# A change to a kernel

A Trainium2 kernel in Tile for eight cores. Each change is traced through the code before it is run; then its result is given, and at the end why.

## The inputs

From the reference program:

~~~python
kernel_name = 'mk_seq_preln_d1_jaxref_r4_00af31'
~~~

The reference program's inputs, by name, type and shape, before any split over the cores:

~~~text
L0_attn_x: bfloat16 [4, 2048, 256]
L0_attn_Wq: bfloat16 [256, 256]
L0_attn_bq: bfloat16 [256]
L0_attn_Wk: bfloat16 [256, 256]
L0_attn_bk: bfloat16 [256]
L0_attn_Wv: bfloat16 [256, 256]
L0_attn_bv: bfloat16 [256]
L0_attn_Wo: bfloat16 [256, 256]
L0_attn_bo: bfloat16 [256]
L0_ffn_W_r: bfloat16 [256, 256]
L0_ffn_W_k: bfloat16 [256, 256]
L0_ffn_W_v: bfloat16 [256, 256]
L0_ffn_mu_r: bfloat16 [256]
L0_ffn_mu_k: bfloat16 [256]
~~~

## The kernel

This version passes the check below.

~~~python
import contextlib
import numpy as np
import concourse.bass as bass
from concourse import mybir
from concourse.masks import make_identity
F32 = mybir.dt.float32
BF16 = mybir.dt.bfloat16
ACT = mybir.ActivationFunctionType
ALU = mybir.AluOpType
AX = mybir.AxisListType
E = 256
H = 16
N = 2048
NQ = 128
NT = 8
NB = 16
HORDER = (0, 2, 4, 6, 1, 3, 5, 7, 8, 10, 12, 14, 9, 11, 13, 15)
STAND_IN = 52.0
def input_shard_spec():
    return {"L0_attn_x": (("core_a", "core_b"), None, None)}
def kernel(tc, ins, outs):
    nc = tc.nc
    x = ins["L0_attn_x"]
    out = outs[0]
    pid = nc.sync.partition_id()
    half = nc.sync.snap(pid % 2)
    own = nc.sync.snap((pid % 2) * 1024)
    pe_half = nc.tensor.snap((nc.tensor.partition_id() % 2) * 128)
    halo = nc.sync.snap(2047 - (pid % 2) * 1024)
    with contextlib.ExitStack() as st:
        cst = st.enter_context(tc.tile_pool(name="cst", bufs=1))
        wk = st.enter_context(tc.tile_pool(name="wk", bufs=2))
        ps_s = st.enter_context(tc.psum_pool(name="ps_s", bufs=2))
        ps_a = st.enter_context(tc.psum_pool(name="ps_a", bufs=1))
        ps_m = st.enter_context(tc.psum_pool(name="ps_m", bufs=1))
        nc.scalar.preload_act_table(ACT.Exp)
        x_sb = cst.tile([128, NB, E], BF16, name="x_sb")
        xq = cst.tile([128, NT, E], BF16, name="xq")
        wnat = {}
        for w in ("L0_attn_Wk", "L0_attn_Wq", "L0_attn_Wv", "L0_attn_Wo", "L0_ffn_W_r", "L0_ffn_W_k", "L0_ffn_W_v"):
            wnat[w] = cst.tile([128, 2, E], BF16, name="n_" + w)
        def load_w(eng, w):
            eng.dma_start(out=wnat[w][:], in_=ins[w][:, :].rearrange("(o p) f -> p o f", p=128))
        xv = x[0, :, :].rearrange("(h b p) f -> p b h f", h=2, p=128)
        def load_x(b0):
            nc.sync.dma_start(out=x_sb[:, b0:b0 + 2, :], in_=xv[:, b0 // 2, :, :])
        def load_xh(b0, nb, h):
            nc.sync.dma_start(out=x_sb[:, b0:b0 + nb, :].rearrange("p (b h) f -> p b h f", h=2)[:, :, h, :],
                              in_=xv[:, b0 // 2:(b0 + nb) // 2, h, :])
        ident = cst.tile([128, 128], BF16, name="ident")
        make_identity(nc, ident[:])
        zt = cst.tile([128, 512], BF16, name="zt")
        nc.vector.memset(zt[:], 0.0)
        load_x(0)
        load_x(2)
        load_w(nc.scalar, "L0_attn_Wk")
        load_w(nc.scalar, "L0_attn_Wq")
        cols = cst.tile([128, 3, 2], BF16, name="cols")
        def load_col(k, vn):
            nc.gpsimd.dma_start(out=cols[:, k, :], in_=ins[vn][:].rearrange("(c p) -> p c", p=128),
                                allow_slow_non_contiguous=True)
        mhalf = cst.tile([128, 4], F32, name="mhalf")
        nc.gpsimd.memset(mhalf[:], -0.5)
        v_aug = cst.tile([128, NB, H, 17], BF16, name="v_aug")
        nc.gpsimd.memset(v_aug[:, :, :, 16:17], 1.0)
        load_col(0, "L0_attn_bq")
        chan = np.arange(128)
        par = (chan // 16) % 2
        hm = np.zeros((128, 8), np.float32)
        hm[chan, chan // 16] = 1.0
        ptab = nc.inline_tensor(np.concatenate([np.stack([1 - par, par], 1), hm], 1).astype(np.float32),
                                name="ptab")
        pm = cst.tile([128, 10], F32, name="pm")
        hmask = pm[:, 2:10]
        load_x(4)
        load_x(6)
        nc.sync.dma_start(out=pm[:], in_=ptab[:, :])
        load_w(nc.scalar, "L0_attn_Wv")
        bv_bc = cst.tile([128, E], BF16, name="bv_bc")
        bo_bc = cst.tile([128, E], BF16, name="bo_bc")
        nc.sync.dma_start(out=bv_bc[:], in_=ins["L0_attn_bv"][:].partition_broadcast(128))
        load_xh(8, 8, 0)
        load_xh(8, 8, 1)
        nc.sync.dma_start(out=xq[:], in_=x[0, bass.ds(own, 1024), :].rearrange("(b p) f -> p b f", p=128))
        hx = cst.tile([1, E], BF16, name="hx")
        nc.sync.dma_start(out=hx[:], in_=x[0, bass.ds(halo, 1), :])
        for w in ("L0_attn_Wo", "L0_ffn_W_r", "L0_ffn_W_k", "L0_ffn_W_v"):
            load_w(nc.sync, w)
        nc.sync.dma_start(out=bo_bc[:], in_=ins["L0_attn_bo"][:].partition_broadcast(128))
        table = nc.inline_tensor(np.array([[0.0], [1.0]], np.float32), name="half_table")
        halff = cst.tile([1, 1], F32, name="halff")
        nc.sync.dma_start(out=halff[:], in_=table[bass.ds(half, 1), :])
        wq = cst.tile([128, 2, 2, 2, 128], BF16, name="wq")
        nc.vector.memset(wq[:], 0.0)
        ones = cst.tile([128, 1], BF16, name="ones")
        rec_all = cst.tile([128, NT, H], F32, name="rec_all")
        rec_h = cst.tile([H, 1], F32, name="rec_h")
        yT = cst.tile([128, 2, NT * NQ + 1], BF16, name="yT")
        NP = 4
        pbuf = [cst.tile([128, 3 * 512], BF16, name=f"pbuf{i}") for i in range(NP)]
        bias_q = cst.tile([128, 2, 2], F32, name="bias_q")
        mu = cst.tile([128, 2, 2], F32, name="mu")
        mu1 = cst.tile([128, 2, 2], F32, name="mu1")
        xb = cst.tile([128, NT, E], F32, name="xb")
        wkT = cst.tile([128, 2, E], BF16, name="wkT")
        wvT = cst.tile([128, 2, E], BF16, name="wvT")
        woT = cst.tile([128, 2, E], BF16, name="woT")
        wrA = cst.tile([128, 2, E], BF16, name="wrA")
        wrB = cst.tile([128, 2, E], BF16, name="wrB")
        wkA = cst.tile([128, 2, E], BF16, name="wkA")
        wkB = cst.tile([128, 2, E], BF16, name="wkB")
        wv2 = cst.tile([128, 2, E], BF16, name="wv2")
        def wt_psum(w, bank):
            for ih in range(2):
                for oh in range(2):
                    nc.tensor.transpose(bank[:, ih * 256 + oh * 128: ih * 256 + oh * 128 + 128],
                                        wnat[w][:, oh, ih * 128:(ih + 1) * 128], ident[:])
            return bank[:, 0:512].rearrange("p (i o) -> p i o", i=2)
        def mbank(dt):
            n = 512 if dt == F32 else 1024
            return ps_m.tile([128, n], dt, name="m", tag="m")
        def warm(dst, k):
            for _ in range(k):
                nc.tensor.matmul(dst, lhsT=zt[:, 0:128], rhs=zt[:, 0:dst.shape[-1]], start=True, stop=True)
        def bn(src, npart=128, cnt=[0]):
            cnt[0] += 1
            bs = wk.tile([128, 6], F32, name="bs", tag="bs", bufs=8)
            nc.vector.bn_stats(out=bs[:npart], in_=src)
            return bs
        def rstd(var, n, npart, rs):
            ve = wk.tile([128, 4], F32, name="ve", tag="ve", bufs=4)
            nc.vector.tensor_scalar(out=ve[:npart, :n], in0=var, scalar1=1e-5, scalar2=None, op0=ALU.add)
            nc.gpsimd.tensor_tensor(out=rs, in0=ve[:npart, :n], in1=mhalf[:npart, :n], op=ALU.pow)
        def ln_apply(dst, src, mean, rs):
            nc.vector.tensor_scalar(out=dst, in0=src, scalar1=mean, scalar2=rs, op0=ALU.subtract, op1=ALU.mult)
        kT = cst.tile([128, 2, N], BF16, name="kT")
        qT = cst.tile([128, 2, 2, NT * NQ], BF16, name="qT")
        xnT = cst.tile([128, 2, N], BF16, name="xnT")
        xn_all = cst.tile([128, NB, E], BF16, name="xn_all")
        mv_all = cst.tile([128, NB, 2], F32, name="mv_all")
        rs_all = cst.tile([128, NB], F32, name="rs_all")
        nmr = cst.tile([128, NB], F32, name="nmr")
        bst = {}
        def stats(b):
            bst[b] = bn(x_sb[:, b, :])
        def aggr(b):
            nc.vector.bn_aggr(out=mv_all[:, b, :], in_=bst[b][:])
        def blk_rstd(b0, n):
            rstd(mv_all[:, b0:b0 + n, 1], n, 128, rs_all[:, b0:b0 + n])
        def v_apply(b):
            ln_apply(xn_all[:, b, :], x_sb[:, b, :], mv_all[:, b, 0:1], rs_all[:, b:b + 1])
        def blk_nmr(b0, n):
            sl = slice(b0, b0 + n)
            nc.vector.scalar_tensor_tensor(out=nmr[:, sl], in0=mv_all[:, sl, 0], scalar=-1.0, in1=rs_all[:, sl],
                                           op0=ALU.mult, op1=ALU.mult)
        def p_apply(b):
            nc.gpsimd.tensor_scalar(out=xn_all[:, b, :], in0=x_sb[:, b, :], scalar1=rs_all[:, b:b + 1],
                                    scalar2=nmr[:, b:b + 1], op0=ALU.mult, op1=ALU.add)
        def blk_tr(b0, n, bank, eng="dve"):
            for b in range(n):
                for i in range(2):
                    nc.tensor.transpose(bank[:, i * n * 128 + b * 128: i * n * 128 + b * 128 + 128],
                                        xn_all[:, b0 + b, i * 128:(i + 1) * 128], ident[:])
            dst = xnT[:, :, b0 * 128:(b0 + n) * 128]
            src = bank[:, 0:2 * n * 128].rearrange("p (i c) -> p i c", i=2)
            if eng == "act":
                nc.scalar.copy(dst, src)
            else:
                nc.vector.tensor_copy(dst, src)
        def half_k(G, b0, n, bank, eng="dve"):
            nc_ = n * 128
            for i in range(2):
                nc.tensor.matmul(bank[:, 0:nc_], lhsT=wkT[:, i, G * 128:(G + 1) * 128],
                                 rhs=xnT[:, i, b0 * 128:b0 * 128 + nc_], start=(i == 0), stop=(i == 1))
            dst = kT[:, G, b0 * 128:b0 * 128 + nc_]
            if eng == "act":
                nc.scalar.copy(dst, bank[:, 0:nc_])
            elif eng == "both":
                nc.scalar.copy(dst[:, 0:nc_ // 2], bank[:, 0:nc_ // 2])
                nc.vector.tensor_copy(dst[:, nc_ // 2:], bank[:, nc_ // 2:nc_])
            else:
                nc.vector.tensor_copy(dst, bank[:, 0:nc_])
        def quad_k(qd, G, bank):
            half_k(G, 4 * qd, 4, bank)
        def pair_v(kb, bank):
            for u in range(2):
                for i in range(2):
                    nc.tensor.matmul(bank[:, u * 256:(u + 1) * 256],
                                     lhsT=xnT[:, i, (kb + u) * 128:(kb + u + 1) * 128],
                                     rhs=wvT[:, i, :], start=(i == 0), stop=(i == 1))
            nc.vector.tensor_tensor(
                out=v_aug[:, kb:kb + 2, :, 0:16],
                in0=bank[:, 0:512].rearrange("p (u h d) -> p u h d", u=2, h=H),
                in1=bv_bc[:, :].rearrange("p (h d) -> p h d", h=H).unsqueeze(1).to_broadcast([128, 2, H, 16]),
                op=ALU.add)
        def q_mm(t, e, G, dst):
            for i in range(2):
                nc.tensor.matmul(dst, lhsT=wq[:, i, e, G, :], rhs=xnT[:, i, bass.ds(pe_half + 2 * t * NQ, NQ)],
                                 start=(i == 0), stop=(i == 1))
        def q_proj(t, e, bq):
            for G in range(2):
                q_mm(t, e, G, bq[:, G * NQ:(G + 1) * NQ])
            nc.vector.tensor_tensor(
                out=qT[:, e, :, t * NQ:(t + 1) * NQ], in0=bq[:, 0:2 * NQ].rearrange("p (g c) -> p g c", g=2),
                in1=bias_q[:, e, :].unsqueeze(2).to_broadcast([128, 2, NQ]), op=ALU.add)
        units = [(t, kq, h) for t in range(NT) for kq in range(4) for h in HORDER]
        chunks = [units[i:i + 3] for i in range(0, len(units), 3)]
        NC = len(chunks)
        acc = {}
        stile = {}
        def emit_s(n):
            ch = chunks[n]
            s = stile[n] = ps_s.tile([128, 3, 512], F32, name="s", tag="s")
            for i in range(4):
                for u, (t, kq, h) in enumerate(ch):
                    G, j, e = h // 8, (h % 8) // 2, h % 2
                    kb = 4 * kq + i
                    nc.tensor.matmul(s[:, u, i * NQ:(i + 1) * NQ],
                                     lhsT=kT[32 * j:32 * j + 32, G, kb * 128:(kb + 1) * 128],
                                     rhs=qT[32 * j:32 * j + 32, e, G, t * NQ:(t + 1) * NQ],
                                     start=True, stop=True)
        def emit_exp(n):
            p_ = pbuf[n % NP]
            nu = len(chunks[n])
            nc.scalar.activation(out=p_[:, 0:nu * 512], in_=stile[n][:, 0:nu, :].rearrange("p u c -> p (u c)"),
                                 func=ACT.Exp, bias=-STAND_IN)
        def emit_pv(n, extra):
            p_ = pbuf[n % NP]
            done = []
            for u, (t, kq, h) in enumerate(chunks[n]):
                first = kq == 0 and h == HORDER[0]
                last = kq == 3 and h == HORDER[-1]
                if first:
                    acc[t] = ps_a.tile([128, 512], F32, name="acc", tag="acc")
                for i in range(4):
                    o = (u * 4 + i) * NQ
                    nc.tensor.matmul(acc[t][:, h * 17:(h + 1) * 17], lhsT=p_[:, o:o + 128],
                                     rhs=v_aug[:, 4 * kq + i, h, :], start=first and i == 0, stop=last and i == 3,
                                     skip_group_check=True)
                if kq == 3 and h == HORDER[7]:
                    normalise(t, 0)
                if last:
                    normalise(t, 1)
                    done.append(t)
            if not done:
                for _ in range(extra):
                    nc.tensor.matmul(acc[t][:, 272:512], lhsT=zt[:, 0:128], rhs=zt[:, 0:240], start=False, stop=False,
                                     skip_group_check=True)
            return done
        hs_ = {}
        def normalise(t, G):
            a3 = acc[t][:, 136 * G:136 * G + 136].rearrange("p (h c) -> p h c", h=8)
            rec = rec_all[:, t, 8 * G:8 * G + 8]
            nc.vector.reciprocal(rec, a3[:, :, 16])
            hs = hs_[t, G] = wk.tile([128, 128], BF16, name=f"hs{G}", tag=f"hs{G}")
            nc.vector.tensor_tensor(out=hs[:].rearrange("p (h d) -> p h d", h=8), in0=a3[:, :, 0:16],
                                    in1=rec.unsqueeze(2).to_broadcast([128, 8, 16]), op=ALU.mult)
        def post(t):
            T = {}
            c0 = t * NQ + 1
            def s1(bt=None):
                bt = bt or mbank(BF16)
                hT = T["hT"] = wk.tile([128, 2, NQ], BF16, name="hT", tag="hT")
                for i in range(2):
                    nc.tensor.transpose(bt[:, i * 128:i * 128 + NQ], hs_[t, i][:], ident[:])
                nc.vector.tensor_copy(hT[:], bt[:, 0:256].rearrange("p (i c) -> p i c", i=2))
            def s2():
                bo, hT = mbank(F32), T["hT"]
                for i in range(2):
                    nc.tensor.matmul(bo[:, 0:256], lhsT=hT[:, i, :], rhs=woT[:, i, :], start=(i == 0), stop=(i == 1))
                x1 = T["x1"] = wk.tile([128, E], F32, name="x1", tag="x1", bufs=3)
                nc.vector.tensor_tensor(out=x1[:], in0=bo[:, 0:256], in1=xb[:, t, :], op=ALU.add)
                bs = bn(x1[:])
                mv = T["mv"] = wk.tile([128, 2], F32, name="mv2", tag="mv2")
                rs = T["rs"] = wk.tile([128, 1], F32, name="rs2", tag="rs2")
                nc.vector.bn_aggr(out=mv[:], in_=bs[:])
                rstd(mv[:, 1:2], 1, 128, rs[:])
            def s3():
                y = T["y"] = wk.tile([128, E], BF16, name="y", tag="y")
                ln_apply(y[:], T["x1"][:], T["mv"][:, 0:1], T["rs"][:, 0:1])
            def s4():
                bt, y = mbank(BF16), T["y"]
                for i in range(2):
                    nc.tensor.transpose(bt[:, i * 128:i * 128 + NQ], y[:, i * 128:(i + 1) * 128], ident[:])
                nc.vector.tensor_copy(yT[:, :, c0:c0 + NQ], bt[:, 0:256].rearrange("p (i c) -> p i c", i=2))
            def s5(o):
                bk = mbank(F32)
                for q, (wA, sh) in enumerate(((wkB, 0), (wkA, 1))):
                    for i in range(2):
                        nc.tensor.matmul(bk[:, 0:NQ], lhsT=wA[:, i, o * 128:(o + 1) * 128],
                                         rhs=yT[:, i, c0 - 1 + sh:c0 - 1 + sh + NQ],
                                         start=(q == 0 and i == 0), stop=(q == 1 and i == 1))
                if o == 0:
                    T["ka"] = wk.tile([128, 2, NQ], BF16, name="ka", tag="ka")
                u_ = wk.tile([128, NQ], F32, name="u_", tag="u_")
                nc.vector.tensor_scalar(out=u_[:], in0=bk[:, 0:NQ], scalar1=0.0, scalar2=None, op0=ALU.max)
                nc.vector.tensor_tensor(out=T["ka"][:, o, :], in0=u_[:], in1=u_[:], op=ALU.mult)
            def s6(q):
                if q == 0:
                    T["br"] = mbank(F32)
                wA, sh = ((wrB, 0), (wrA, 1))[q]
                for i in range(2):
                    nc.tensor.matmul(T["br"][:, 0:256], lhsT=yT[:, i, c0 - 1 + sh:c0 - 1 + sh + NQ], rhs=wA[:, i, :],
                                     start=(q == 0 and i == 0), stop=(q == 1 and i == 1))
            def s7():
                th = T["th"] = wk.tile([128, E], F32, name="th", tag="th")
                nc.scalar.activation(out=th[:], in_=T["br"][:, 0:256], func=ACT.Tanh, scale=0.5)
            def s8():
                bv, ka = mbank(F32), T["ka"]
                for o in range(2):
                    nc.tensor.matmul(bv[:, 0:256], lhsT=ka[:, o, :], rhs=wv2[:, o, :], start=(o == 0), stop=(o == 1))
                mm = wk.tile([128, E], F32, name="mm", tag="mm")
                nc.vector.scalar_tensor_tensor(out=mm[:], in0=T["th"][:], scalar=1.0, in1=bv[:, 0:256],
                                               op0=ALU.add, op1=ALU.mult)
                ob = T["ob"] = cst.tile([128, E], BF16, name=f"ob{t}")
                nc.vector.tensor_tensor(out=ob[:], in0=mm[:], in1=T["x1"][:], op=ALU.add)
            def s9():
                ob = T["ob"]
                ev = cst.tile([128, 8, E], BF16, name=f"ev{t}")
                with tc.collective(replica_groups=[list(range(8))], shared_outs=[ev[:]], sems=1) as cc:
                    (recv,) = cc.sems
                    inc = cc.remote_dma_broadcast_einops(ev[:], ob[:], remote_sem=recv, repeat="R p f -> S p R f")
                    cc.wait_inc(recv, inc, acquire=[ev[:]])
                ov = out[:, :, :].rearrange("b n f -> (b n) f").rearrange("(r n) f -> n r f", r=8)
                nc.sync.dma_start(out=ov[t * NQ:(t + 1) * NQ], in_=ev[:])
            d = 7 if t == 0 else 0
            return [(1, s1), (2, s2), (4, s3), (5, s4), (8 + d, lambda: s5(0)), (9 + d, lambda: s5(1)), (10 + d, lambda: s6(0)),
                    (11 + d, lambda: s6(1)), (12 + d, s7), (13 + d, s8), (14 + d, s9)]
        X = {}
        def h_q():
            b = mbank(F32)
            for G in range(2):
                for e in range(2):
                    for i in range(2):
                        nc.tensor.matmul(b[:, G:G + 1], lhsT=wq[:, i, e, G, :], rhs=xnT[:, i, N - 1:N],
                                         start=(e == 0 and i == 0), stop=(e == 1 and i == 1))
            qh = wk.tile([128, 2], F32, name="qh", tag="qh", bufs=1)
            nc.vector.scalar_tensor_tensor(out=qh[:], in0=cols[:, 0, :], scalar=4.0, in1=b[:, 0:2], op0=ALU.mult, op1=ALU.add)
            X["qd"] = wk.tile([128, 2, 8], BF16, name="qd", tag="qd", bufs=1)
            for G in range(2):
                nc.vector.tensor_scalar(out=X["qd"][:, G, :], in0=hmask, scalar1=qh[:, G:G + 1],
                                        scalar2=None, op0=ALU.mult)
        def h_s(part):
            if part == 0:
                X["s"] = mbank(F32)
            b = X["s"]
            for kb in range(8 * part, 8 * part + 8):
                for G in range(2):
                    nc.tensor.matmul(b[:, kb * 16 + G * 8:kb * 16 + G * 8 + 8], lhsT=kT[:, G, kb * 128:(kb + 1) * 128],
                                     rhs=X["qd"][:, G, :], start=True, stop=True)
        def h_exp():
            X["p"] = wk.tile([128, NB, H], BF16, name="ph", tag="ph", bufs=1)
            nc.scalar.activation(out=X["p"][:].rearrange("p k h -> p (k h)"), in_=X["s"][:, 0:256], func=ACT.Exp,
                                 bias=-STAND_IN)
        def h_pv(part):
            if part == 0:
                X["o"] = mbank(F32)
            b = X["o"]
            for kb in range(4 * part, 4 * part + 4):
                nc.tensor.matmul(b[0:H, 0:272], lhsT=X["p"][:, kb, :], rhs=v_aug[:, kb, :, :].rearrange("p h c -> p (h c)"),
                                 start=(kb == 0), stop=(kb == NB - 1))
            if part < 3:
                return
            o3 = b[0:H, 0:272].rearrange("p (h c) -> p h c", h=H)
            dg = wk.tile([H, H], F32, name="dg", tag="dg", bufs=1)
            nc.vector.tensor_tensor(out=dg[:], in0=o3[:, :, 16], in1=ident[0:H, 0:H], op=ALU.mult)
            nc.vector.tensor_reduce(out=rec_h[:], in_=dg[:], axis=AX.X, op=ALU.add)
            nc.vector.reciprocal(rec_h[:], rec_h[:])
            X["h"] = wk.tile([H, H, 16], BF16, name="hh", tag="hh", bufs=1)
            nc.vector.scalar_tensor_tensor(out=X["h"][:], in0=o3[:, :, 0:16], scalar=rec_h[:, 0:1],
                                           in1=ident[0:H, 0:H].unsqueeze(2).to_broadcast([H, H, 16]), op0=ALU.mult, op1=ALU.mult)
        def h_c():
            b = mbank(F32)
            for i in range(2):
                nc.tensor.matmul(b[:, i:i + 1], lhsT=X["h"][:, 8 * i:8 * i + 8, :].rearrange("p h d -> p (h d)"),
                                 rhs=ones[0:H, 0:1], start=True, stop=True)
            X["hc"] = wk.tile([128, 2], BF16, name="hc", tag="hc", bufs=1)
            nc.vector.tensor_copy(X["hc"][:], b[:, 0:2])
        def h_o():
            b = mbank(F32)
            for i in range(2):
                nc.tensor.matmul(b[0:1, 0:256], lhsT=X["hc"][:, i:i + 1], rhs=woT[:, i, :], start=(i == 0), stop=(i == 1))
            x1 = X["x1"] = wk.tile([1, E], F32, name="x1h", tag="x1h", bufs=1)
            nc.vector.tensor_tensor(out=x1[:], in0=b[0:1, 0:256], in1=bo_bc[0:1, :], op=ALU.add)
            nc.vector.tensor_tensor(out=x1[:], in0=x1[:], in1=hx[:], op=ALU.add)
            bs = bn(x1[:], 1)
            mv = X["mv"] = wk.tile([1, 2], F32, name="mvh", tag="mvh", bufs=1)
            rs = X["rs"] = wk.tile([1, 1], F32, name="rsh", tag="rsh", bufs=1)
            nc.vector.bn_aggr(out=mv[:], in_=bs[0:1])
            rstd(mv[:, 1:2], 1, 1, rs[:])
        def h_y():
            y = X["y"] = wk.tile([1, E], BF16, name="yh", tag="yh", bufs=1)
            ln_apply(y[:], X["x1"][:], X["mv"][:, 0:1], X["rs"][:, 0:1])
            X["m"] = wk.tile([1, 1], BF16, name="hf", tag="hf", bufs=1)
            nc.vector.tensor_copy(X["m"][:], halff[:])
        def h_t():
            b = mbank(F32)
            for i in range(2):
                nc.tensor.matmul(b[:, i:i + 1], lhsT=X["y"][:, i * 128:(i + 1) * 128], rhs=X["m"][:], start=True, stop=True)
            nc.vector.tensor_copy(yT[:, :, 0:1], b[:, 0:2].unsqueeze(2))
        ET = mybir.EngineType
        late = {}
        def later(n, f):
            late.setdefault(n, []).append(f)
        def w_late(k):
            a = wt_psum(("L0_attn_Wo", "L0_ffn_W_r", "L0_ffn_W_k", "L0_ffn_W_v")[k], mbank(BF16))
            if k == 0:
                nc.vector.tensor_copy(woT[:], a)
            elif k == 3:
                nc.vector.tensor_scalar(out=wv2[:], in0=a, scalar1=0.5, scalar2=None, op0=ALU.mult)
            else:
                A, B = ((wrA, wrB), (wkA, wkB))[k - 1]
                for i in range(2):
                    nc.vector.tensor_scalar(out=A[:, i, :], in0=a[:, i, :], scalar1=mu[:, k - 1, i:i + 1], scalar2=None, op0=ALU.mult)
                    nc.vector.tensor_scalar(out=B[:, i, :], in0=a[:, i, :], scalar1=mu1[:, k - 1, i:i + 1], scalar2=None, op0=ALU.mult)
        with tc.manual_schedule(engines={ET.PE, ET.Activation, ET.DVE, ET.Pool}):
            wmt = ps_m.tile([128, 512], F32, name="m", tag="m")
            warm(wmt[:], 6)
            for b0 in (0, 2):
                stats(b0)
                stats(b0 + 1)
                aggr(b0)
                aggr(b0 + 1)
                blk_rstd(b0, 2)
            wt = ps_s.tile([128, 3, 1024], BF16, name="wt", tag="s")
            a = wt_psum("L0_attn_Wk", wt[:, 0, :])
            nc.scalar.copy(wkT[:], a)
            a = wt_psum("L0_attn_Wq", wt[:, 1, :])
            for e in range(2):
                nc.scalar.mul(wq[:, :, e, :, :].rearrange("p i G (j e d) -> p i (G j) e d", e=2, d=16)[:, :, :, e, :],
                              a.rearrange("p i (m e d) -> p i m e d", e=2, d=16)[:, :, :, e, :], 4.0)
            warm(wmt[:], 2)
            v_apply(0)
            v_apply(1)
            v_apply(2)
            v_apply(3)
            r0 = ps_s.tile([128, 3, 1024], BF16, name="r0", tag="s")
            blk_tr(0, 2, r0[:, 0, :], "act")
            for e in range(2):
                nc.vector.tensor_scalar(out=bias_q[:, e, :], in0=cols[:, 0, :], scalar1=pm[:, e:e + 1], scalar2=4.0,
                                        op0=ALU.mult, op1=ALU.mult)
            bq = ps_a.tile([128, 512], F32, name="bq", tag="acc")
            q_mm(0, 0, 0, bq[:, 0:NQ])
            q_mm(0, 1, 0, bq[:, 2 * NQ:3 * NQ])
            blk_tr(2, 2, r0[:, 1, :], "dve")
            r1 = ps_s.tile([128, 3, 512], F32, name="r1", tag="s")
            half_k(0, 0, 2, r1[:, 0, :], "act")
            nc.vector.tensor_scalar(out=qT[:, 0, 0, 0:NQ], in0=bq[:, 0:NQ], scalar1=bias_q[:, 0, 0:1], scalar2=None, op0=ALU.add)
            half_k(0, 2, 2, r1[:, 1, :], "both")
            emit_s(0)
            nc.vector.tensor_scalar(out=qT[:, 1, 0, 0:NQ], in0=bq[:, 2 * NQ:3 * NQ], scalar1=bias_q[:, 1, 0:1], scalar2=None,
                                    op0=ALU.add)
            stats(4)
            stats(5)
            def first():
                bq2 = mbank(F32)
                q_mm(0, 0, 1, bq2[:, 0:NQ])
                q_mm(0, 1, 1, bq2[:, NQ:2 * NQ])
                nc.vector.tensor_tensor(out=qT[:, :, 1, 0:NQ], in0=bq2[:, 0:2 * NQ].rearrange("p (e c) -> p e c", e=2),
                                        in1=bias_q[:, :, 1:2].to_broadcast([128, 2, NQ]), op=ALU.add)
                quad_k(0, 1, mbank(F32))
                a = wt_psum("L0_attn_Wv", mbank(BF16))
                nc.vector.tensor_copy(wvT[:], a)
                pair_v(0, mbank(F32))
                pair_v(2, mbank(F32))
                for b in range(6, 8):
                    stats(b)
                for b in range(4, 8):
                    aggr(b)
                blk_rstd(4, 4)
            def st_pair(b):
                for k in range(2):
                    stats(b + k)
                for k in range(2):
                    aggr(b + k)
            def prep(qd):
                b0 = 4 * qd
                blk_nmr(b0, 4)
                for b in range(b0, b0 + 4):
                    p_apply(b)
            def misc_consts():
                nc.gpsimd.memset(ones[:], 1.0)
                nc.vector.tensor_copy(mu[:], cols[:, 1:3, :])
                nc.vector.tensor_scalar(out=mu1[:], in0=mu[:], scalar1=-1.0, scalar2=1.0, op0=ALU.mult, op1=ALU.add)
            def xb_add(t):
                nc.gpsimd.tensor_tensor(out=xb[:, t, :], in0=xq[:, t, :], in1=bo_bc[:], op=ALU.add)
            later(0, first)
            later(1, lambda: prep(1))
            for qd, n0 in ((1, 2), (2, 7), (3, 12)):
                later(n0, lambda qd=qd: blk_tr(4 * qd, 4, mbank(BF16)))
                later(n0 + 1, lambda qd=qd: quad_k(qd, 0, mbank(F32)))
                later(n0 + 2, lambda qd=qd: pair_v(4 * qd, mbank(F32)))
                later(n0 + 3, lambda qd=qd: pair_v(4 * qd + 2, mbank(F32)))
                later(n0 + 4, lambda qd=qd: quad_k(qd, 1, mbank(F32)))
            later(2, lambda: st_pair(8))
            later(3, lambda: st_pair(10))
            later(3, lambda: blk_rstd(8, 4))
            later(5, lambda: prep(2))
            later(6, lambda: st_pair(12))
            later(7, lambda: st_pair(14))
            later(7, lambda: blk_rstd(12, 4))
            later(9, lambda: prep(3))
            later(11, lambda: load_col(1, "L0_ffn_mu_r"))
            later(11, lambda: load_col(2, "L0_ffn_mu_k"))
            later(14, misc_consts)
            for t in range(NT):
                later(15 + t, lambda t=t: xb_add(t))
            for t in range(1, NT):
                b0 = {1: 0, 2: 8}.get(t, (64 * (t - 1)) // 3)
                for e in range(2):
                    later(b0 + 17 + e, lambda t=t, e=e: q_proj(t, e, mbank(F32)))
            for k, n in enumerate((15, 32, 34, 36)):
                later(n, lambda k=k: w_late(k))
            for n, f in ((19, h_q), (20, lambda: h_s(0)), (21, lambda: h_s(1)), (22, h_exp), (28, lambda: h_pv(0)),
                         (29, lambda: h_pv(1)), (30, lambda: h_pv(2)), (31, lambda: h_pv(3)), (32, h_c), (33, h_o),
                         (35, h_y), (36, h_t)):
                later(n, f)
            for n in range(NC + 1):
                if n < NC:
                    emit_exp(n)
                if n + 1 < NC:
                    emit_s(n + 1)
                if n > 0:
                    for t in emit_pv(n - 1, 0):
                        for k, f in post(t):
                            later(n + k, f)
                for f in late.pop(n, []):
                    f()
            for n in sorted(late):
                for f in late[n]:
                    f()
~~~

## The check

Each version is built for the chip and then run in the instruction-level simulator with its race detector on. The run must end, and the outputs must be finite and agree with the reference within bounds. A version can fail by a data race, a semaphore race, a deadlock, NaN or inf, wrong values, a read of memory that it has not written, or a refusal by the build. The simulator fills memory that was never written with NaN and refuses most reads of bytes that still belong to an earlier tile. Tile gives a tile its slot at its first write; tiles of one tag take their slots in the order in which the code first writes them, while other ready work may be reordered; a deadlock over slots is found when the kernel is built.

## Change 1, to the kernel above

~~~diff
--- before.py
+++ after.py
@@ -96,7 +96,7 @@
         rec_all = cst.tile([128, NT, H], F32, name="rec_all")
         rec_h = cst.tile([H, 1], F32, name="rec_h")
         yT = cst.tile([128, 2, NT * NQ + 1], BF16, name="yT")
-        NP = 4
+        NP = 8
         pbuf = [cst.tile([128, 3 * 512], BF16, name=f"pbuf{i}") for i in range(NP)]
         bias_q = cst.tile([128, 2, 2], F32, name="bias_q")
         mu = cst.tile([128, 2, 2], F32, name="mu")
@@ -415,7 +415,8 @@
                     nc.vector.tensor_scalar(out=B[:, i, :], in0=a[:, i, :], scalar1=mu1[:, k - 1, i:i + 1], scalar2=None, op0=ALU.mult)
         with tc.manual_schedule(engines={ET.PE, ET.Activation, ET.DVE, ET.Pool}):
             wmt = ps_m.tile([128, 512], F32, name="m", tag="m")
-            warm(wmt[:], 6)
+            nc.tensor.matmul(wmt[:, 0:128], lhsT=zt[:, 0:128], rhs=zt[:, bass.ds(pe_half, 128)], start=True, stop=True)
+            warm(wmt[:], 5)
             for b0 in (0, 2):
                 stats(b0)
                 stats(b0 + 1)
@@ -429,101 +430,120 @@
             for e in range(2):
                 nc.scalar.mul(wq[:, :, e, :, :].rearrange("p i G (j e d) -> p i (G j) e d", e=2, d=16)[:, :, :, e, :],
                               a.rearrange("p i (m e d) -> p i m e d", e=2, d=16)[:, :, :, e, :], 4.0)
-            warm(wmt[:], 2)
             v_apply(0)
             v_apply(1)
             v_apply(2)
             v_apply(3)
             r0 = ps_s.tile([128, 3, 1024], BF16, name="r0", tag="s")
+            warm(wmt[:], 1)
             blk_tr(0, 2, r0[:, 0, :], "act")
             for e in range(2):
                 nc.vector.tensor_scalar(out=bias_q[:, e, :], in0=cols[:, 0, :], scalar1=pm[:, e:e + 1], scalar2=4.0,
                                         op0=ALU.mult, op1=ALU.mult)
+            stats(4)
+            blk_tr(2, 2, r0[:, 1, :], "dve")
+            r1 = ps_s.tile([128, 3, 512], F32, name="r1", tag="s")
+            half_k(0, 0, 2, r1[:, 0, :], "act")
             bq = ps_a.tile([128, 512], F32, name="bq", tag="acc")
             q_mm(0, 0, 0, bq[:, 0:NQ])
             q_mm(0, 1, 0, bq[:, 2 * NQ:3 * NQ])
-            blk_tr(2, 2, r0[:, 1, :], "dve")
-            r1 = ps_s.tile([128, 3, 512], F32, name="r1", tag="s")
-            half_k(0, 0, 2, r1[:, 0, :], "act")
             nc.vector.tensor_scalar(out=qT[:, 0, 0, 0:NQ], in0=bq[:, 0:NQ], scalar1=bias_q[:, 0, 0:1], scalar2=None, op0=ALU.add)
             half_k(0, 2, 2, r1[:, 1, :], "both")
+            a = wt_psum("L0_attn_Wv", mbank(BF16))
+            nc.scalar.copy(wvT[:], a)
             emit_s(0)
             nc.vector.tensor_scalar(out=qT[:, 1, 0, 0:NQ], in0=bq[:, 2 * NQ:3 * NQ], scalar1=bias_q[:, 1, 0:1], scalar2=None,
                                     op0=ALU.add)
-            stats(4)
             stats(5)
+            stats(6)
+            stats(7)
+            for b in range(4, 8):
+                aggr(b)
+            blk_rstd(4, 4)
+            def abank():
+                return ps_a.tile([128, 512], F32, name="am", tag="acc")
             def first():
-                bq2 = mbank(F32)
+                bq2 = abank()
                 q_mm(0, 0, 1, bq2[:, 0:NQ])
                 q_mm(0, 1, 1, bq2[:, NQ:2 * NQ])
                 nc.vector.tensor_tensor(out=qT[:, :, 1, 0:NQ], in0=bq2[:, 0:2 * NQ].rearrange("p (e c) -> p e c", e=2),
                                         in1=bias_q[:, :, 1:2].to_broadcast([128, 2, NQ]), op=ALU.add)
                 quad_k(0, 1, mbank(F32))
-                a = wt_psum("L0_attn_Wv", mbank(BF16))
-                nc.vector.tensor_copy(wvT[:], a)
-                pair_v(0, mbank(F32))
-                pair_v(2, mbank(F32))
-                for b in range(6, 8):
-                    stats(b)
-                for b in range(4, 8):
-                    aggr(b)
-                blk_rstd(4, 4)
             def st_pair(b):
                 for k in range(2):
                     stats(b + k)
                 for k in range(2):
                     aggr(b + k)
-            def prep(qd):
+            def prep(qd, nv=0):
                 b0 = 4 * qd
                 blk_nmr(b0, 4)
-                for b in range(b0, b0 + 4):
+                for b in range(b0, b0 + 4 - nv):
                     p_apply(b)
+                for b in range(b0 + 4 - nv, b0 + 4):
+                    v_apply(b)
             def misc_consts():
                 nc.gpsimd.memset(ones[:], 1.0)
                 nc.vector.tensor_copy(mu[:], cols[:, 1:3, :])
                 nc.vector.tensor_scalar(out=mu1[:], in0=mu[:], scalar1=-1.0, scalar2=1.0, op0=ALU.mult, op1=ALU.add)
             def xb_add(t):
                 nc.gpsimd.tensor_tensor(out=xb[:, t, :], in0=xq[:, t, :], in1=bo_bc[:], op=ALU.add)
+            def tr4(qd):
+                bank = mbank(BF16)
+                blk_tr(4 * qd, 4, bank)
             later(0, first)
-            later(1, lambda: prep(1))
-            for qd, n0 in ((1, 2), (2, 7), (3, 12)):
-                later(n0, lambda qd=qd: blk_tr(4 * qd, 4, mbank(BF16)))
-                later(n0 + 1, lambda qd=qd: quad_k(qd, 0, mbank(F32)))
-                later(n0 + 2, lambda qd=qd: pair_v(4 * qd, mbank(F32)))
-                later(n0 + 3, lambda qd=qd: pair_v(4 * qd + 2, mbank(F32)))
-                later(n0 + 4, lambda qd=qd: quad_k(qd, 1, mbank(F32)))
+            later(2, lambda: prep(1, 2))
             later(2, lambda: st_pair(8))
+            later(3, lambda: tr4(1))
             later(3, lambda: st_pair(10))
             later(3, lambda: blk_rstd(8, 4))
+            later(4, lambda: quad_k(1, 0, mbank(F32)))
+            later(4, lambda: pair_v(0, abank()))
             later(5, lambda: prep(2))
+            later(5, lambda: pair_v(2, mbank(F32)))
+            later(5, lambda: pair_v(4, abank()))
+            later(6, lambda: quad_k(1, 1, mbank(F32)))
             later(6, lambda: st_pair(12))
-            later(7, lambda: st_pair(14))
-            later(7, lambda: blk_rstd(12, 4))
-            later(9, lambda: prep(3))
+            later(7, lambda: tr4(2))
+            later(8, lambda: quad_k(2, 0, mbank(F32)))
+            later(8, lambda: st_pair(14))
+            later(8, lambda: blk_rstd(12, 4))
+            later(9, lambda: pair_v(6, mbank(F32)))
+            later(10, lambda: pair_v(8, mbank(F32)))
+            later(10, lambda: prep(3))
+            later(11, lambda: quad_k(2, 1, mbank(F32)))
+            later(12, lambda: tr4(3))
+            later(13, lambda: quad_k(3, 0, mbank(F32)))
+            later(14, lambda: pair_v(10, mbank(F32)))
+            later(15, lambda: pair_v(12, mbank(F32)))
+            later(16, lambda: quad_k(3, 1, mbank(F32)))
+            later(17, lambda: pair_v(14, mbank(F32)))
             later(11, lambda: load_col(1, "L0_ffn_mu_r"))
             later(11, lambda: load_col(2, "L0_ffn_mu_k"))
             later(14, misc_consts)
             for t in range(NT):
                 later(15 + t, lambda t=t: xb_add(t))
             for t in range(1, NT):
-                b0 = {1: 0, 2: 8}.get(t, (64 * (t - 1)) // 3)
+                b0 = {1: 1, 2: 19}.get(t, (64 * (t - 1)) // 3)
                 for e in range(2):
                     later(b0 + 17 + e, lambda t=t, e=e: q_proj(t, e, mbank(F32)))
-            for k, n in enumerate((15, 32, 34, 36)):
+            for k, n in enumerate((24, 27, 28, 35)):
                 later(n, lambda k=k: w_late(k))
-            for n, f in ((19, h_q), (20, lambda: h_s(0)), (21, lambda: h_s(1)), (22, h_exp), (28, lambda: h_pv(0)),
-                         (29, lambda: h_pv(1)), (30, lambda: h_pv(2)), (31, lambda: h_pv(3)), (32, h_c), (33, h_o),
-                         (35, h_y), (36, h_t)):
+            for n, f in ((20, h_q), (21, lambda: h_s(0)), (22, lambda: h_s(1)), (23, h_exp), (30, lambda: h_pv(0)),
+                         (31, lambda: h_pv(1)), (32, lambda: h_pv(2)), (33, lambda: h_pv(3)), (34, h_c), (35, h_o),
+                         (37, h_y), (38, h_t)):
                 later(n, f)
+            pv = 0
             for n in range(NC + 1):
                 if n < NC:
                     emit_exp(n)
                 if n + 1 < NC:
                     emit_s(n + 1)
-                if n > 0:
-                    for t in emit_pv(n - 1, 0):
+                lag = 6 if n < 18 else max(1, 6 - (n - 18) // 2)
+                while pv <= n - lag:
+                    for t in emit_pv(pv, 0):
                         for k, f in post(t):
                             later(n + k, f)
+                    pv += 1
                 for f in late.pop(n, []):
                     f()
             for n in sorted(late):
~~~

### Trace

1. The diff, in order.
 - `NP = 8`: eight `pbuf` tiles of [128, 1536] bf16, so four more, 3 KiB per partition each.
 - Prelude warm-up: one matmul with `rhs=zt[:, bass.ds(pe_half, 128)]` into `wmt`, then five more; the later `warm(wmt[:], 2)` becomes `warm(wmt[:], 1)` placed after `r0`.
 - Prelude order: `q_mm` moves after `half_k(0, 0, 2, ...)`; the Wv transpose and `wvT` copy move in from `first`; `stats(4..7)`, `aggr`, `blk_rstd(4, 4)` move in too.
 - `abank()`: a new PSUM tile in `ps_a`, tag "acc", bufs=1, used by `first`, `pair_v(0)` and `pair_v(4)`.
 - `prep(qd, nv)`: the last `nv` blocks go to the Vector engine by `v_apply`.
 - New trip numbers for `tr4`, `quad_k`, `pair_v`, `q_proj`, `w_late` and the `h_*` pieces.
 - Main loop: PV runs behind by `lag`, 6 falling to 1.

2. The first warm-up matmul. `pe_half` is 0 or 128, so columns 0..127 or 128..255 of the 512-column `zt` are read. `zt` is memset before this. The output is 128 fp32 columns in one bank. In bounds and written.

3. Does `pbuf` reuse break with the lag? `emit_exp(n)` writes slot n % 8, last used by chunk n-8. At trip n-2 with lag 6, PV reaches chunk n-8, so its reader is issued before the overwrite. Trip 8 writes slot 0; PV of chunk 0 was issued at trip 6. Later lags are shorter, which only widens the margin. At n = NC the lag is 1, so the last chunk NC-1 is also consumed. This closes.

4. Can `abank` collide with `acc[0]` in the single "acc" slot? `bq` comes first, then `bq2` at trip 0, `pair_v(0)` at 4, `pair_v(4)` at 5. `acc[0]` is first written by `emit_pv(0)`, and `while pv <= n - lag` first holds at n = 6. All `abank` users are issued before that, and each is read by its Vector instruction in the same call. No overlap and no cyclic wait.

5. Are the V rows there before PV? Units are 16 per (t, kq), three per chunk. Chunks 0 to 5 need kb 0..3: `pair_v(0)` and `pair_v(2)` at trips 4 and 5, PV of chunk 0 at 6. Chunk 5 (first of kq=1) runs PV at 11; `pair_v(4)` and `pair_v(6)` are at 5 and 9. Chunk 10 runs at 16; `pair_v(8)` and `pair_v(10)` are at 10 and 14. Chunk 16: at n=20 lag is 5 and PV reaches 15, at n=21 it reaches 16; `pair_v(12)` and `pair_v(14)` are at 15 and 17. All written first.

6. Are the K rows there before the scores? Each trip runs `emit_exp(n)`, then `emit_s(n + 1)`, then PV, and only at its end `for f in late.pop(n, [])`. So a `quad_k` registered at trip k serves chunk k+2 at the earliest.
 - Chunk 2 holds unit 8 (h=8, G=1), emitted at trip 1; `quad_k(0, 1)` in `first` is at trip 0. Good.
 - kq=1, G=0 starts at unit 16. Chunk 5 is `units[15:18]`: (0,0,15), (0,1,0), (0,1,2). `emit_s(5)` is issued at trip 4, before that trip's late list. It reads `kT[32 * j:32 * j + 32, G, kb * 128:(kb + 1) * 128]` with G=0 and kb = 4..7, that is columns 512..1023.
 - The new registration is `later(4, lambda: quad_k(1, 0, mbank(F32)))`, which runs at the end of trip 4, after `emit_s(5)`.

7. Does any other line write `kT[:, 0, 512:1024]` earlier? The prelude has `half_k(0, 0, 2, ...)` and `half_k(0, 2, 2, ...)`, columns 0..255 and 256..511. `first` writes G=1, columns 0..511. `quad_k(1, 1)` is at trip 6. `kT` has no memset. The old code ran `quad_k(1, 0)` at n0+1 = 3, one trip before `emit_s(5)`; the new one lands one trip late.

8. Could the scheduler move the K matmuls ahead of the scores? The block is `manual_schedule` for PE, Activation, DVE and Pool, and the dependency follows traced order: the score matmul precedes the `kT` copy, giving write-after-read, not read-after-write. The Trainium skill's PSUM page also states that MATMULs start and complete in program order, so the score matmuls of chunk 5 come before the matmuls whose result the copy stores. The read takes unwritten bytes on every schedule. `kT` is a bufs=1 constant with its own tag, so these are never-written bytes, filled with NaN, rather than another tile's data.

9. The other K hand-offs, briefly. `quad_k(1, 1)` at 6 against unit 24, chunk 8, emitted at 7: good. `quad_k(2, 0)` at 8 against chunk 10 at 9: good. `quad_k(2, 1)` at 11 against chunk 13 at 12: good. `quad_k(3, 0)` at 13 against chunk 16 at 15: good. `quad_k(3, 1)` at 16 against chunk 18 at 17: good. `q_proj(1)` at 18 and 19 against chunk 21 at 20: good. Only the first one is late.

10. The remaining moves. `tr4(1)` at 3 follows `prep(1, 2)` at 2, and `blk_rstd(4, 4)` is in the prelude. `post(0)` is created at n=24 (lag 3, PV reaches 21); s2 at 26 follows `w_late(0)` at 24, and s5 at 39 follows `h_t` at 38. `X["o"]` spans trips 30..33 with no other `mbank` call between. The Vector `v_apply` operands are SBUF with [P,1] fp32 scalars, legal. No further fault.

11. Weighing. One fault is certain on all schedules: chunk 5's score matmuls for heads 0 and 2 read `kT` group 0, blocks 4 to 7, before any instruction has written them. It is met at trip 4. NaN in the scores would be the consequence, but the read of never-written memory comes first. The forecast is a failure by reading unwritten memory, with NaN as the nearest alternative label.

Verdict before the run: it reads memory that it has not written, or goes out of bounds (chance of passing: 3 in 100).

### Result

The version read memory that it had not written, or went out of bounds.

~~~text
concourse.bass_interp.WorkerFailure: Worker process crashed during simulation: 1 (exit code 1), 2 (exit code 1), 3 (exit code 1), 4 (exit code 1), 5 (exit code 1), 6 (exit code 1), 7 (exit code 1), 8 (exit code 1)
Worker 1 raised RuntimeError: Attempt to read data for sbuf tensor kT_186 (id: 50) accessed memory that's uninitialized
(The other workers' errors are in this exception's `raised`, and on stderr.)
~~~

## Trying a fix

Steps 6 and 7 found this fault. The message's `kT_186` is the kernel's `kT`; its id 50 names no column, and all 8 workers stop alike. The repair must run `quad_k(1, 0)` after `tr4(1)` but before `emit_s(5)`, which only the end of trip 3 offers.

~~~diff
--- before.py
+++ after.py
@@ -497,5 +497,5 @@
             later(3, lambda: st_pair(10))
             later(3, lambda: blk_rstd(8, 4))
-            later(4, lambda: quad_k(1, 0, mbank(F32)))
+            later(3, lambda: quad_k(1, 0, mbank(F32)))
             later(4, lambda: pair_v(0, abank()))
             later(5, lambda: prep(2))
~~~

At trip 3 the list runs `tr4(1)` first, so `xnT` blocks 4 to 7 exist, and `kT` group 0 is filled before trip 4 issues `emit_s(5)`. No tile is added. The two `mbank` tiles of that trip follow each other, each read by its own copy. The later K, V, Q and `h_*` deadlines recount correctly. What remains is a second fault hidden behind this early stop, which seems unlikely. Chance of passing: 93 in 100.

The patched version passed the check.

The pass confirms that the unwritten read is gone and that no further fault stops this run; the patched version was not run on a chip. The patch cures the fault, giving up the trip between `tr4(1)` and `quad_k(1, 0)`. "which only the end of trip 3 offers" is false: trip 4 before `emit_s(5)` would also do. "all 8 workers stop alike" overreads: eight exit codes are printed, but only Worker 1's error.

## Why change 1 failed

The deciding rule is the code's order plus the check's refusal of unwritten bytes: a producer in a trip's late list comes after the scores that the same trip issues. Before the change, `quad_k(1, 0)` sat at `n0 + 1` = 3, one trip ahead of its reader. A chip would be harmed too: by the Trainium skill's PSUM page matmuls keep program order, so the scores would use leftover SBUF bytes. Not run there.

The trace in hindsight. The forecast of the trace was right, and for the real cause. Step 6 decided it, by placing `emit_s(5)` before the late list of trip 4; steps 7 and 8 ruled out an earlier writer and a reordering.

Step 1 has one slip: it says that `stats(4..7)` move into the prelude, but `stats(4)` and `stats(5)` were already there, and only `stats(6)` and `stats(7)` came from `first`. Recounted: chunk 10 contains units 30 to 32 and is emitted at trip 9, after `quad_k(2, 0)` at 8; chunk 16 (units 48 to 50) is emitted at 15, after `quad_k(3, 0)` at 13; PV reaches chunk 21 at trip 24, where the lag is 3.

The patched version keeps the lag, the `abank` uses and every other new trip number, so its pass agrees with the closings of steps 3 to 5, 9 and 10.

To carry over. When hand-scheduled producers are moved to other trips of a software pipeline, compare each with the trip that issues its first reader, and check which comes first inside that trip: here work listed for trip n runs after the scores of chunk n + 1.
